# A change to a kernel

A Trainium2 kernel in raw Bass for eight cores. Each change is traced through the code before it is run; then its result is given, and at the end why.

## The inputs

From the reference program:

~~~python
kernel_name = 'mk_macaron_d1_jaxref_1024_1c3033'
def setup_inputs(seed: int = 0):
    np.random.seed(seed)
    _w = jnp.asarray
    def _L0_attn_setup():
        import jax, jax.numpy as jnp
        import numpy as np
        D_MODEL = 1024
        N_HEADS = 16
        D_HEAD = D_MODEL // N_HEADS
        SEQ = 4096
        BATCH = 1
        key = jax.random.key(seed)
        kx, kq, kk, kv, ko = jax.random.split(key, 5)
        scale = (1.0 / D_MODEL) ** 0.5
        return {'x': jax.random.normal(kx, (BATCH, SEQ, D_MODEL), dtype=jnp.float32), 'W_Q': jax.random.normal(kq, (D_MODEL, D_MODEL), dtype=jnp.float32) * scale, 'W_K': jax.random.normal(kk, (D_MODEL, D_MODEL), dtype=jnp.float32) * scale, 'W_V': jax.random.normal(kv, (D_MODEL, D_MODEL), dtype=jnp.float32) * scale, 'W_o': jax.random.normal(ko, (D_MODEL, D_MODEL), dtype=jnp.float32) * scale}
    _L0_attn_in = _L0_attn_setup()
    def _L0_ffn_setup():
        import jax, jax.numpy as jnp
        import numpy as np
        B, S, D, E = (4, 4096, 1024, 8)
        key = jax.random.key(seed)
        k1, k2, k3, k4, k5 = jax.random.split(key, 5)
        scale = 1.0 / np.sqrt(D)
        return {'x': jax.random.normal(k1, (B, S, D), dtype=jnp.float32), 'Wg': jax.random.normal(k2, (D, D), dtype=jnp.float32) * scale, 'bg': jnp.zeros((D,), dtype=jnp.float32), 'We': jax.random.normal(k3, (E, D, D), dtype=jnp.float32) * scale, 'be': jnp.zeros((E, D), dtype=jnp.float32)}
    _L0_ffn_in = _L0_ffn_setup()
    _d = {
        "L0_attn_x": _L0_attn_in["x"],
        "L0_attn_W_Q": _L0_attn_in["W_Q"],
        "L0_attn_W_K": _L0_attn_in["W_K"],
        "L0_attn_W_V": _L0_attn_in["W_V"],
        "L0_attn_W_o": _L0_attn_in["W_o"],
        "L0_ffn_Wg": _L0_ffn_in["Wg"],
        "L0_ffn_bg": _L0_ffn_in["bg"],
        "L0_ffn_We": _L0_ffn_in["We"],
        "L0_ffn_be": _L0_ffn_in["be"],
    }
    _x0 = _d["L0_attn_x"]
    _d["L0_attn_x"] = jax.random.normal(jax.random.fold_in(jax.random.key(seed), 1), (4, 4096, 1024), dtype=_x0.dtype)
    del _x0
    return _d
~~~

## The kernel

This version passes the check below. Parts that the changes do not touch are left out, as marked.

~~~python
import contextlib
import numpy as np
import concourse.bass as bass
import concourse.mybir as mybir
from concourse.bass_utils import run_bass_kernel_spmd
from concourse.bass_core_rust import IndirectOffsetOnAxis
F32 = mybir.dt.float32
BF16 = mybir.dt.bfloat16
U32 = mybir.dt.uint32
AX = mybir.AxisListType.X
AF = mybir.ActivationFunctionType
ALU = mybir.AluOpType
B, S, D, H, DH, E = 4, 4096, 1024, 16, 64, 8
NT = S // 128
NOWN = NT // 2
EXP_SHIFT = 20.0
LN_EPS = 1e-5
NEG_BIG = -1e30
SKIP = 65536
def build_masks(role):
    k = np.arange(128)[:, None]
    q = np.arange(128)[None, :]
    tri = np.where(k > q, NEG_BIG, 0.0)
    blk = np.full((128, 128), NEG_BIG if role == 0 else 0.0)
    return np.ascontiguousarray(np.concatenate([tri, blk], axis=1).astype(np.float32))
class Program:
    def __init__(self, nc):
        self.nc = nc
        self.parts = []
        self.sems = []
        self.end = nc.alloc_semaphore("phase_end")
        self.clear = nc.alloc_semaphore("phase_clear")
    def sem(self, name):
        s = self.nc.alloc_semaphore(name)
        self.sems.append(s)
        return s
    def phase(self, sp, pe, act, dve, pool):
        self.parts.append((sp, pe, act, dve, pool, self.sems))
        for s in self.sems:
            self.nc.release_semaphore(s)
        self.sems = []
    def run(self, e, which):
        for i, part in enumerate(self.parts):
            part[which](e)
            e.drain().then_inc(self.end, 1)
            e.wait_ge(self.end, 5 * (i + 1))
            if which == 4:
                for s in part[5]:
                    e.sem_clear(s)
                e.drain().then_inc(self.clear, 1)
            e.wait_ge(self.clear, i + 1)
def build_program():
    nc = bass.Bass("TRN2", target_bir_lowering=False)
    def din(name, shape):
        return nc.dram_tensor(name, shape, F32, kind="ExternalInput").ap()
    def scratch(name, shape, dt=F32):
        return nc.dram_tensor(name, shape, dt, kind="Internal").ap()
    x_in = din("x_in", [S, D])
    wg_in = din("wg_in", [D, D])
    bg_b = din("bg_b", [128, D])
    we_rows = din("we_rows", [E * 512, 2 * D])
    be_in = din("be_in", [E, D])
    wq_in = din("wq_in", [D, D])
    wk_in = din("wk_in", [D, D])
    wv_in = din("wv_in", [D, D])
    wo_in = din("wo_in", [D, D])
    mask_in = din("mask_in", [128, 256])
    out_d = nc.dram_tensor("out_d", [NOWN * 128, D], F32, kind="ExternalOutput").ap()
    we_d = scratch("we_d", [E * 512, 4 * D], BF16)
    x1_d = scratch("x1_d", [S, D])
    x2_d = scratch("x2_d", [NOWN * 128, D])
    kh_d = scratch("kh_d", [8, 128, S], BF16)
    kl_d = scratch("kl_d", [8, 128, S], BF16)
    qh_d = scratch("qh_d", [8, 128, NOWN * 128], BF16)
    ql_d = scratch("ql_d", [8, 128, NOWN * 128], BF16)
    v_d = scratch("v_d", [H, 128, NT * 128], BF16)
    def const(name, a):
        return nc.inline_tensor(np.ascontiguousarray(a, dtype=np.float32), name=name).ap()
    ident32 = const("ident32", np.eye(128))
    sconst_c = const("sconst_c", np.stack([np.full(128, LN_EPS), np.full(128, -EXP_SHIFT)], 1))
    ones_c = const("ones_c", np.ones((128, 128)))
    before_c = const("before_c", np.triu(np.ones((128, 128)), 1))
    iota_c_c = const("iota_c_c", np.broadcast_to(np.arange(128), (128, 128)))
    steps_c = const("steps_c", np.broadcast_to(128 * np.arange(48), (128, 48)))
    iota_s_c = const("iota_s_c", np.broadcast_to(np.arange(48), (128, 48)))
    iota_p_c = const("iota_p_c", np.arange(128).reshape(128, 1))
    first32_c = const("first32_c", np.broadcast_to((np.arange(128) % 32 == 0)[:, None], (128, 64)))
    tokno_c = const("tokno_c", np.arange(NT)[None, :] * 128 + np.arange(128)[:, None] + 1)
    A = nc.alloc_sbuf_tensor
    sconst = A("sconst", [128, 2], F32)
    id32 = A("id32", [128, 128], F32)
    maskf = A("maskf", [128, 256], F32)
    maskb = A("maskb", [128, 256], BF16)
    idb = A("idb", [128, 128], BF16)
    first32 = A("first32", [128, 64], F32)
    quarter = A("quarter", [128, 128], BF16)
    bg_sb = A("bg_sb", [128, D], F32)
    ones128 = A("ones128", [128, 128], F32)
    before128 = A("before128", [128, 128], F32)
    iota_c = A("iota_c", [128, 128], F32)
    steps = A("steps", [128, 48], F32)
    iota_s = A("iota_s", [128, 48], F32)
    iota_p = A("iota_p", [128, 1], F32)
    tokno = A("tokno", [128, NT], F32)
    PS = [nc.alloc_psum_tensor(f"ps{i}", [128, 1024], F32) for i in range(4)]
    eps_ap = sconst[:, 0:1]
    shift_ap = sconst[:, 1:2]
    prog = Program(nc)
    def sem(name):
        return prog.sem(name)
    def sems(name, n):
        return [prog.sem(f"{name}{i}") for i in range(n)]
    def pool_sems(name, n):
        return [nc.alloc_semaphore(f"{name}{i}") for i in range(n)]
    def phase_consts():
        s_cst = sem("cst")
        consts = [(id32, ident32), (sconst, sconst_c), (bg_sb, bg_b), (maskf, mask_in),
                  (ones128, ones_c), (before128, before_c), (iota_c, iota_c_c),
                  (steps, steps_c), (iota_s, iota_s_c), (iota_p, iota_p_c), (tokno, tokno_c), (first32, first32_c)]
        def sp(e):
            for sb, src in consts:
                e.dma_start(out=sb[:], in_=src).then_inc(s_cst, 16)
        def dve(e):
            e.wait_ge(s_cst, 16 * len(consts))
            e.tensor_copy(out=idb[:], in_=id32[:])
            e.tensor_copy(out=maskb[:], in_=maskf[:])
            e.memset(quarter[:, 0:32], 1.0)
            e.memset(quarter[:, 32:128], 0.0)
        def none(e):
            pass
        prog.phase(sp, none, none, dve, none)
    def phase_ffn(tag, src_d, dst_d, ntiles, split):
        ntok = ntiles * 128
        nb = ntiles + E - 1
        fs = contextlib.ExitStack()
        def T(name, shape, dt=F32):
            return fs.enter_context(nc.sbuf_tensor(tag + name, shape, dt))
        wg = T("wg", [128, 8 * D])
        we = T("we", [128, 16 * D], BF16)
        beb = T("beb", [128, D])
        xt = [T(f"xt{i}", [128, D]) for i in range(3)]
        xln = [T(f"xln{i}", [128, D]) for i in range(2)]
        xT = [T(f"xT{i}", [128, D]) for i in range(2)]
        lg = [T(f"lg{i}", [128, D]) for i in range(2)]
        exps = T("exps", [128, D], BF16)
        bns = [T(f"bns{i}", [128, 12]) for i in range(2)]
        mv = T("mv", [128, ntiles * 2])
        lnvar = T("lnvar", [128, ntiles])
        sume = T("sume", [128, ntiles])
        rec = T("rec", [128, ntiles])
        mx8 = [T(f"mx8{i}", [128, 8]) for i in range(2)]
        nmx = [T(f"nmx{i}", [128, 1]) for i in range(2)]
        mi8 = [T(f"mi8{i}", [128, 8], U32) for i in range(2)]
        eu = [T(f"eu{i}", [128, 1], U32) for i in range(2)]
        ef = [T(f"ef{i}", [128, 1]) for i in range(2)]
        oh = T("oh", [128, ntiles * 8])
        cnt = T("cnt", [128, (ntiles + 1) * 8])
        val = T("val", [128, ntiles * 4])
        cmp_e = T("cmpe", [128, 8 * ntiles])
        tl = T("tl", [128, 8])
        end = T("end", [128, 8])
        base = T("base", [128, 8])
        place = T("place", [128, ntiles * 8])
        slot = T("slot", [128, ntiles])
        ge = T("ge", [128, ntiles * (nb + 1)])
        toh = T("toh", [128, ntiles * nb])
        sdiv = T("sdiv", [128, ntiles])
        pmod = T("pmod", [128, ntiles])
        cmp_b = T("cmpb", [128, nb * 8])
        eb = T("eb", [128, nb])
        same = T("same", [128, nb])
        bsel = T("bsel", [128, nb])
        wsel = T("wsel", [128, nb])
        bidx = T("bidx", [128, nb], U32)
        widx = [T(f"widx{g}", [128, nb], U32) for g in range(4)]
        poh = [T(f"poh{i}", [128, 128]) for i in range(2)]
        tval = [T(f"tval{i}", [128, nb * 4]) for i in range(2)]
        gidx = T("gidx", [128, nb], U32)
        gfl = T("gfl", [128, nb])
        empty = T("empty", [128, nb])
        sfl = T("sfl", [128, nb])
        sidx = T("sidx", [128, nb], U32)
        stat = T("stat", [128, nb * 4])
        xg = [T(f"xg{i}", [128, D]) for i in range(4)]
# ... lines 185 to 189 left out
        def v3(t, b):
            return t[:].rearrange("p (a b) -> p a b", b=b)
# ... lines 192 to 195 left out
        def g(name):
            return sem(tag + "_" + name)
        s_wg = sems(tag + "_wg", 4)
        s_x = sems(tag + "_x", 3)
# ... lines 200 to 206 left out
        w_hi, w_lo = g("whi"), g("wlo")
        w_out = pool_sems(tag + "_wout", 2) if split else None
        e_xl = g("exl")
        e_xn, e_tp, e_xT, e_mm, e_ad, e_rl, e_fi = [g("e" + n) for n in ("xn", "tp", "xT", "mm", "ad",
                                                                          "rl", "fi")]
        def sp(e):
            def x_load(t):
                if t >= 3:
                    e.wait_ge(s_xn, t - 2)
                e.dma_start(out=xt[t % 3][:], in_=src_d[t * 128:(t + 1) * 128, :]).then_inc(s_x[t % 3], 16)
            def w_load(j):
                if j >= 2:
                    e.wait_ge(w_lo, j - 1)
                e.dma_start(out=wst[j % 2], in_=we_rows[j * 128:(j + 1) * 128, :]).then_inc(w_in[j % 2], 16)
            x_load(0)
            for q in range(4):
                e.dma_start(out=wg[:, q * 2048:(q + 1) * 2048].rearrange("p (c d) -> p c d", c=2),
                            in_=wg_in[q * 256:(q + 1) * 256, :].rearrange(
                                "(c p) d -> p c d", p=128)).then_inc(s_wg[q], 16)
            for t in range(1, ntiles):
                x_load(t)
                if split:
                    w_load(t - 1)
            if split:
                w_load(ntiles - 1)
        def pe(e):
            def gate_transposes(t):
                e.wait_ge(s_xn, t + 1)
                if t >= 2:
                    e.wait_ge(s_xT, t - 1)
                for c in range(8):
                    ins = e.transpose(out=PS[t % 2][:, c * 128:(c + 1) * 128],
                                      in_=xln[t % 2][:, c * 128:(c + 1) * 128], identity=id32[:])
                ins.then_inc(s_tp, 1)
# ... lines 241 to 253 left out
            def route():
                e.wait_ge(s_c, ntiles + 1)
                e.wait_ge(s_xT, ntiles)
                e.matmul(PS[0][:, 512:520], ones128[:], cnt3[:, ntiles, :], start=True, stop=True)
                e.matmul(PS[0][:, 0:ntiles * 8], before128[:], oh[:], start=True, stop=False)
                e.matmul(PS[0][:, 0:ntiles * 8], ones128[:], cnt[:, 0:ntiles * 8], start=False,
                         stop=True).then_inc(s_rt, 1)
                for t in range(ntiles):
                    e.wait_ge(s_po, t + 1)
                    e.wait_ge(s_tv, t + 1)
                    e.matmul(PS[1][:, 0:nb * 4], poh[t % 2][:], tval[t % 2][:], start=(t == 0),
                             stop=(t == ntiles - 1)).then_inc(s_om, 1)
            def tile_transposes(s):
                e.wait_ge(e_xn, s + 1)
                if s == 0:
                    e.wait_ge(s_ro, 1)
                if s == 1:
                    e.wait_ge(s_gi, 1)
                if s >= 2:
                    e.wait_ge(e_xl, s - 1)
                for c in range(8):
                    ins = e.transpose(out=PS[s % 2][:, c * 128:(c + 1) * 128],
                                      in_=xe[s % 2][:, c * 128:(c + 1) * 128], identity=id32[:])
                ins.then_inc(e_tp, 1)
# ... lines 278 to 307 left out
        def act(e):
            def deviation(t):
                e.wait_ge(s_ag, t + 1)
                e.activation(out=lnvar[:, t:t + 1], in_=mv[:, 2 * t + 1:2 * t + 2], func=AF.Ln,
                             bias=eps_ap).then_inc(s_lv, 1)
                e.wait_ge(s_lv, t + 1)
                e.activation(out=val3[:, t, 3:4], in_=lnvar[:, t:t + 1], func=AF.Exp,
                             scale=-0.5).then_inc(s_rs, 1)
            def gate_copy(t):
                e.wait_ge(s_tp, t + 1)
                if t >= 2:
                    e.wait_ge(s_gm, t - 1)
                e.activation(out=xT[t % 2][:], in_=PS[t % 2][:], func=AF.Copy).then_inc(s_xT, 1)
            def gate_exp(t):
                e.wait_ge(s_ng, t + 1)
                if t >= 1:
                    e.wait_ge(s_se, t)
                e.activation(out=exps[:], in_=lg[t % 2][:], func=AF.Exp, bias=nmx[t % 2][:],
                             accum_out=sume[:, t:t + 1]).then_inc(s_se, 1)
            def tile_copy(s):
                e.wait_ge(e_tp, s + 1)
                if s >= 2:
                    e.wait_ge(e_mm, 4 * (s - 1))
                e.activation(out=eh[s % 2][:], in_=PS[s % 2][:], func=AF.Copy).then_inc(e_xT, 1)
            def tile_relu(s):
                e.wait_ge(e_ad, s + 1)
                if s >= 2:
                    e.wait_ge(e_sc[s % 2], 16 * (s // 2))
                e.activation(out=ho[s % 2][:], in_=PS[2 + s % 2][:], func=AF.Relu,
                             scale=stat3[:, s, 1:2]).then_inc(e_rl, 1)
            def weight_high(j):
                e.wait_ge(w_in[j % 2], 16 * (j // 2 + 1))
                if j >= 2:
                    e.wait_ge(w_out[j % 2], 16 * (j // 2))
                e.activation(out=wpt[j % 2][:, 0:2048], in_=wst[j % 2], func=AF.Copy).then_inc(w_hi, 1)
            deviation(0)
            deviation(1)
            gate_copy(0)
            for t in range(ntiles):
                if t + 2 < ntiles:
                    deviation(t + 2)
                if t + 1 < ntiles:
                    gate_copy(t + 1)
                if split:
                    weight_high(t)
                gate_exp(t)
            tile_copy(0)
            for s in range(nb):
                if s + 1 < nb:
                    tile_copy(s + 1)
                tile_relu(s)
        def dve(e):
# ... lines 360 to 374 left out
            def gate_choice(t):
# ... lines 376 to 397 left out
                e.wait_ge(s_ef, t + 1)
                e.tensor_single_scalar(out=oh3[:, t, :], in_=iota_s[:, 0:8], scalar=ef[b][:],
                                       op=ALU.is_equal).then_inc(s_oh, 1)
                e.wait_ge(s_oh, t + 1)
                e.wait_ge(s_c, t + 1)
                e.tensor_add(out=cnt3[:, t + 1, :], in0=cnt3[:, t, :], in1=oh3[:, t, :]).then_inc(s_c, 1)
            def route():
                e.wait_ge(s_se, ntiles)
                e.tensor_copy(out=val3[:, :, 0], in_=tokno[:, 0:ntiles])
                e.tensor_copy(out=val3[:, :, 2], in_=mv3[:, :, 0])
                e.reciprocal(out=rec[:], in_=sume[:]).then_inc(s_ro, 1)
                e.wait_ge(s_rt, 1)
                e.tensor_tensor(out=v3(cmp_e, ntiles),
                                in0=PS[0][:, 512:520].unsqueeze(2).broadcast_to([128, 8, ntiles]),
                                in1=steps[:, 0:ntiles].unsqueeze(1).broadcast_to([128, 8, ntiles]),
                                op=ALU.is_gt).then_inc(s_ro, 1)
                e.wait_ge(s_ro, 2)
                e.tensor_scalar_mul(out=val3[:, :, 1], in0=rec[:], scalar1=0.5)
                e.tensor_reduce(out=tl[:], in_=v3(cmp_e, ntiles), axis=AX, op=ALU.add).then_inc(s_ro, 1)
                e.wait_ge(s_ro, 3)
                e.tensor_tensor_scan(out=end[:], data0=tl[:], data1=tl[:], initial=0.0, op0=ALU.add,
                                     op1=ALU.bypass).then_inc(s_ro, 1)
                e.wait_ge(s_ro, 4)
                e.tensor_tensor(out=v3(cmp_b, 8), in0=end[:].unsqueeze(1).broadcast_to([128, nb, 8]),
                                in1=iota_s[:, 0:nb].unsqueeze(2).broadcast_to([128, nb, 8]), op=ALU.is_le)
                e.tensor_sub(out=base[:], in0=end[:], in1=tl[:]).then_inc(s_ro, 1)
                e.wait_ge(s_ro, 5)
# ... lines 425 to 435 left out
                e.tensor_copy(out=bidx[:], in_=bsel[:])
                e.tensor_scalar(out=wsel[:], in0=bsel[:], scalar1=512.0, scalar2=iota_p[:, 0:1],
                                op0=ALU.mult, op1=ALU.add).then_inc(s_ro, 1)
                e.wait_ge(s_ro, 10)
# ... lines 440 to 442 left out
                e.scalar_tensor_tensor(out=v3(place, 8),
                                       in0=base[:].unsqueeze(1).broadcast_to([128, ntiles, 8]),
                                       scalar=128.0,
                                       in1=PS[0][:, 0:ntiles * 8].rearrange("p (a b) -> p a b", b=8),
# ... lines 447 to 452 left out
                e.tensor_tensor(out=ge3[:, :, 0:nb + 1],
                                in0=slot[:].unsqueeze(2).broadcast_to([128, ntiles, nb + 1]),
                                in1=steps[:, 0:nb + 1].unsqueeze(1).broadcast_to([128, ntiles, nb + 1]),
                                op=ALU.is_ge).then_inc(s_ro, 1)
                e.wait_ge(s_ro, 14)
# ... lines 458 to 463 left out
                for t in range(ntiles):
# ... lines 465 to 468 left out
                    e.tensor_tensor(out=v3(tval[t % 2], 4),
                                    in0=toh3[:, t, :].unsqueeze(2).broadcast_to([128, nb, 4]),
                                    in1=val3[:, t, :].unsqueeze(1).broadcast_to([128, nb, 4]),
                                    op=ALU.mult).then_inc(s_tv, 1)
                e.wait_ge(s_om, ntiles)
# ... lines 474 to 487 left out
            def tile_norm(s):
                e.wait_ge(e_x[s % 4], 16 * (s // 4 + 1))
                if s >= 2:
                    e.wait_ge(e_tp, s - 1)
                e.tensor_scalar(out=xe[s % 2][:], in0=xg[s % 4][:], scalar1=stat3[:, s, 2:3],
                                scalar2=stat3[:, s, 3:4], op0=ALU.subtract,
                                op1=ALU.mult).then_inc(e_xn, 1)
            def weight_low(j):
                e.wait_ge(w_hi, j + 1)
                e.tensor_sub(out=wpt[j % 2][:, 2048:4096], in0=wst[j % 2],
                             in1=wpt[j % 2][:, 0:2048]).then_inc(w_lo, 1)
            def tile_low(s):
                e.wait_ge(e_xT, s + 1)
                if s >= 2:
                    e.wait_ge(e_mm, 4 * (s - 1))
                e.tensor_sub(out=el[s % 2][:], in0=PS[s % 2][:], in1=eh[s % 2][:]).then_inc(e_xl, 1)
            def tile_sum(s):
                e.wait_ge(e_mm, 4 * (s + 1))
                e.wait_ge(e_b, 16 * (s + 1))
                e.tensor_add(out=PS[2 + s % 2][:], in0=PS[2 + s % 2][:], in1=beb[:]).then_inc(e_ad, 1)
                e.wait_ge(e_rl, s + 1)
                e.tensor_add(out=ho[s % 2][:], in0=ho[s % 2][:], in1=xg[s % 4][:]).then_inc(e_fi, 1)
# ... lines 510 to 528 left out
        def pool(e):
            def weights(s, q):
                if s >= 1:
                    e.wait_ge(e_mm, 4 * (s - 1) + q + 1)
                    e.wait_ge(e_w[q], 16 * s)
                e.indirect_dma_start(
                    out=we[:, q * 4096:(q + 1) * 4096], out_offset=None, in_=we_d,
                    in_offset=IndirectOffsetOnAxis(ap=widx[q][:, s:s + 1], axis=0),
                    bounds_check=last_row, oob_is_err=False).then_inc(e_w[q], 16)
            def bias(s):
                if s >= 1:
                    e.wait_ge(e_ad, s)
                e.indirect_dma_start(
                    out=beb[:], out_offset=None, in_=be_in,
                    in_offset=IndirectOffsetOnAxis(ap=bidx[:, s:s + 1], axis=0),
                    bounds_check=last_bias, oob_is_err=False).then_inc(e_b, 16)
            def rows(s):
                if s >= 4:
                    e.wait_ge(e_fi, s - 3)
                e.indirect_dma_start(
                    out=xg[s % 4][:], out_offset=None, in_=src_d,
                    in_offset=IndirectOffsetOnAxis(ap=gidx[:, s:s + 1], axis=0)).then_inc(e_x[s % 4], 16)
            def results(s):
                e.wait_ge(e_fi, s + 1)
                e.indirect_dma_start(
                    out=dst_d, out_offset=IndirectOffsetOnAxis(ap=sidx[:, s:s + 1], axis=0),
                    in_=ho[s % 2][:], in_offset=None, bounds_check=last_token,
                    oob_is_err=False).then_inc(e_sc[s % 2], 16)
            last_row, last_bias, last_token = [e.to_reg(n - 1) for n in (E * 512, E, ntok)]
# ... lines 558 to 587 left out
    def phase_kvq():
        fs = contextlib.ExitStack()
        def T(name, shape, dt=F32):
            return fs.enter_context(nc.sbuf_tensor("b" + name, shape, dt))
# ... lines 592 to 610 left out
        vb4 = vb[:].rearrange("p (h i c) -> p h i c", h=H, i=4)
        b_st, b_wh, b_wl = sems("b_st", 3), sem("b_wh"), sem("b_wl")
        b_x = sems("b_x", 3)
        b_bn, b_ag, b_lv, b_rs, b_xn = [sem("b_" + n) for n in ("bn", "ag", "lv", "rs", "xn")]
        b_tp, b_xh, b_xl = sem("b_tp"), sem("b_xh"), sem("b_xl")
        b_vm, b_vh, b_vl = sem("b_vm"), sem("b_vh"), sem("b_vl")
        b_om, b_oh, b_ol = sem("b_om"), sem("b_oh"), sem("b_ol")
        b_vs, b_ks, b_qs = pool_sems("b_store", 3)
        def sp(e):
            def x_load(t):
                if t >= 3:
                    e.wait_ge(b_xn, t - 2)
                e.dma_start(out=xt[t % 3][:], in_=x1_d[t * 128:(t + 1) * 128, :]).then_inc(b_x[t % 3], 16)
            for t in range(3):
                x_load(t)
            for j, (w, q) in enumerate(chunks):
                if j == 3:
                    x_load(3)
                if j >= 3:
                    e.wait_ge(b_wl, j - 2)
                e.dma_start(out=stage[:, (j % 3) * 2048:(j % 3) * 2048 + 2048].rearrange(
                                "p (c d) -> p c d", c=2),
                            in_=wsrc[w][q * 256:(q + 1) * 256, :].rearrange(
                                "(c p) d -> p c d", p=128)).then_inc(b_st[j % 3], 16)
            for t in range(4, NT):
                x_load(t)
        def pe(e):
            def transposes(t):
                e.wait_ge(b_xn, t + 1)
                if t >= 1:
                    e.wait_ge(b_xl, t)
                for c in range(8):
                    ins = e.transpose(out=PS[0][:, c * 128:(c + 1) * 128],
                                      in_=xln[t % 2][:, c * 128:(c + 1) * 128], identity=id32[:])
                ins.then_inc(b_tp, 1)
# ... lines 646 to 692 left out
        def act(e):
            def weight(j):
                w, q = chunks[j]
                e.wait_ge(b_st[j % 3], 16 * (j // 3 + 1))
                e.activation(out=wh[w][:, q * 2048:(q + 1) * 2048],
                             in_=stage[:, (j % 3) * 2048:(j % 3) * 2048 + 2048],
                             func=AF.Copy).then_inc(b_wh, 1)
            def deviation(t):
                e.wait_ge(b_ag, t + 1)
                e.activation(out=lnvar[:, t:t + 1], in_=mv[:, 2 * t + 1:2 * t + 2], func=AF.Ln,
                             bias=eps_ap).then_inc(b_lv, 1)
                e.wait_ge(b_lv, t + 1)
                e.activation(out=rs[:, t:t + 1], in_=lnvar[:, t:t + 1], func=AF.Exp,
                             scale=-0.5).then_inc(b_rs, 1)
            def x_high(t):
                g, i = t // 4, t % 4
                e.wait_ge(b_tp, t + 1)
                if g >= 2:
                    e.wait_ge(b_om, 16 * (g - 1))
                e.activation(out=xh[g % 2][:, i * 1024:(i + 1) * 1024], in_=PS[0][:],
                             func=AF.Copy).then_inc(b_xh, 1)
            def v_high(t):
                g, i = t // 4, t % 4
                e.wait_ge(b_vm, t + 1)
                if i == 0 and g >= 1:
                    e.wait_ge(b_vs, 16 * g)
                e.activation(out=vb4[:, :, i, 0:64],
                             in_=PS[1 + t % 2][:].rearrange("p (h c) -> p h c", c=64),
                             func=AF.Copy).then_inc(b_vh, 1)
            def out_high(g, c8, own):
                n = g * 16 + c8 + 8 * own
                e.wait_ge(b_om, n + 1)
                if c8 == 0 and g >= 1:
                    e.wait_ge(b_qs if own else b_ks, 32 * g)
                width = 256 if own else 512
                buf = qbh if own else kbh
                e.activation(out=buf[:, c8 * width:(c8 + 1) * width],
                             in_=PS[3][:, (n % 2) * 512:(n % 2) * 512 + width],
                             func=AF.Copy).then_inc(b_oh, 1)
            deviation(0)
            deviation(1)
# ... lines 734 to 758 left out
            def weight(j):
                w, q = chunks[j]
                e.wait_ge(b_wh, j + 1)
                cols = slice(q * 2048, (q + 1) * 2048)
                e.tensor_sub(out=wl[w][:, cols], in0=stage[:, (j % 3) * 2048:(j % 3) * 2048 + 2048],
                             in1=wh[w][:, cols]).then_inc(b_wl, 1)
# ... lines 765 to 778 left out
            def x_low(t):
                g, i = t // 4, t % 4
                e.wait_ge(b_xh, t + 1)
                if g >= 2:
                    e.wait_ge(b_om, 16 * (g - 1))
                cols = slice(i * 1024, (i + 1) * 1024)
                e.tensor_sub(out=xl[g % 2][:, cols], in0=PS[0][:], in1=xh[g % 2][:, cols]).then_inc(b_xl, 1)
            def v_low(t):
                i = t % 4
                e.wait_ge(b_vh, t + 1)
                e.tensor_sub(out=vb4[:, :, i, 64:128],
                             in0=PS[1 + t % 2][:].rearrange("p (h c) -> p h c", c=64),
                             in1=vb4[:, :, i, 0:64]).then_inc(b_vl, 1)
            def out_low(g, c8, own):
                n = g * 16 + c8 + 8 * own
                e.wait_ge(b_oh, n + 1)
                if c8 == 0 and g >= 1:
                    e.wait_ge(b_qs if own else b_ks, 32 * g)
                width = 256 if own else 512
                hi, lo = (qbh, qbl) if own else (kbh, kbl)
                cols = slice(c8 * width, (c8 + 1) * width)
                e.tensor_sub(out=lo[:, cols], in0=PS[3][:, (n % 2) * 512:(n % 2) * 512 + width],
                             in1=hi[:, cols]).then_inc(b_ol, 1)
            norm(0)
            norm(1)
            for t in range(4):
                x_low(t)
                weight(t)
                if t + 2 < 4:
                    norm(t + 2)
            for g in range(ng):
                for i in range(4):
                    if g == 0:
                        weight(4 + 2 * i)
                        weight(5 + 2 * i)
                    if i == 3 and g + 1 < ng:
                        norm(4 * (g + 1))
                    v_low(4 * g + i)
                for c8 in range(8):
                    if c8 % 2 == 1 and g + 1 < ng:
                        t = 4 * (g + 1) + c8 // 2
                        if c8 < 7:
                            norm(t + 1)
                        out_low(g, c8, 0)
                        x_low(t)
                    else:
                        out_low(g, c8, 0)
                for c8 in range(8):
                    out_low(g, c8, 1)
        def pool(e):
            for g in range(ng):
                e.wait_ge(b_vl, 4 * (g + 1))
                e.dma_start(out=v_d[:, :, g * 512:(g + 1) * 512].rearrange("h p c -> p h c"),
                            in_=vb[:].rearrange("p (h c) -> p h c", h=H)).then_inc(b_vs, 16)
                e.wait_ge(b_ol, 16 * g + 8)
                for src, dst in ((kbh, kh_d), (kbl, kl_d)):
                    e.dma_start(out=dst[:, :, g * 512:(g + 1) * 512].rearrange("c p t -> p c t"),
                                in_=src.rearrange("p (c t) -> p c t", c=8)).then_inc(b_ks, 16)
                e.wait_ge(b_ol, 16 * g + 16)
                for src, dst in ((qbh, qh_d), (qbl, ql_d)):
                    e.dma_start(out=dst[:, :, g * 256:(g + 1) * 256].rearrange("c p t -> p c t"),
                                in_=src.rearrange("p (c t) -> p c t", c=8)).then_inc(b_qs, 16)
            e.wait_ge(b_vs, 16 * ng)
            e.wait_ge(b_ks, 32 * ng)
            e.wait_ge(b_qs, 32 * ng)
        prog.phase(sp, pe, act, dve, pool)
    def phase_attention(attT, wo_sb):
        fs = contextlib.ExitStack()
        def T(name, shape, dt=F32):
            return fs.enter_context(nc.sbuf_tensor("a" + name, shape, dt))
        NQ = NOWN * 128
        k2 = [T(f"k2{i}", [128, S], BF16) for i in range(2)]
        qh = [T(f"qh{i}", [128, NQ], BF16) for i in range(2)]
        ql = [T(f"ql{i}", [128, NQ], BF16) for i in range(2)]
        v2 = [T(f"v2{i}", [128, NT * 128], BF16) for i in range(2)]
        p32 = [T(f"p32{i}", [128, 1024]) for i in range(3)]
        ph = [T(f"ph{i}", [128, 1024], BF16) for i in range(6)]
        pl = [T(f"pl{i}", [128, 1024], BF16) for i in range(6)]
        ssum = T("ssum", [128, 512])
        lnr = T("lnr", [64, 512])
        rec = T("rec", [64, 512])
        olow = T("olow", [64, 512])
        osum = T("osum", [64, 512])
        fs.close()
        a_k, a_q, a_v = sems("a_k", 2), sems("a_q", 2), sems("a_v", 2)
        a_wo = sem("a_wo")
        a_s, a_p, a_h0, a_h1, a_pl = [sem("a_" + n) for n in ("s", "p", "h0", "h1", "pl")]
        a_o, a_ps, a_ss = sem("a_o"), sem("a_ps"), sem("a_ss")
        a_r, a_lr, a_rc, a_ol, a_os, a_at = [sem("a_" + n) for n in ("r", "lr", "rc", "ol", "os", "at")]
        pairs = [(h, w, m) for h in range(H) for w in range(4) for m in range(4 * w + 4)]
        number = {u: n for n, u in enumerate(pairs)}
        ended = {n: h * 4 + w for n, (h, w, m) in enumerate(pairs) if m == 4 * w + 3}
        last = {(h, w): number[(h, w, 4 * w + 3)] for h in range(H) for w in range(4)}
        def first_col(w, m):
            return max(0, m - 4 * w) * 128
        def cols(t, w, m):
            return t[:].rearrange("p (b q) -> p b q", b=2)[:, :, first_col(w, m):512]
        def out_ps(g):
            return PS[2][:, (g % 2) * 512:(g % 2) * 512 + 512]
        def sum_ps(g):
            return PS[3][:, (g % 2) * 512:(g % 2) * 512 + 512]
        def sp(e):
            def head(h):
                b, c, r = h % 2, h // 2, (h % 2) * 64
                if h >= 2:
                    e.wait_ge(a_o, last[(h - 2, 3)] + 1)
                for i, src in enumerate((kh_d, kl_d)):
                    e.dma_start(out=k2[b][i * 64:(i + 1) * 64, :], in_=src[c, r:r + 64, :]).then_inc(a_k[b], 16)
                for buf, src in ((qh, qh_d), (ql, ql_d)):
                    for i in range(2):
                        e.dma_start(out=buf[b][i * 64:(i + 1) * 64, :],
                                    in_=src[c, r:r + 64, :]).then_inc(a_q[b], 16)
                e.dma_start(out=v2[b][:], in_=v_d[h]).then_inc(a_v[b], 16)
            head(0)
            head(1)
            e.dma_start(out=wo_sb[:].rearrange("p (c d) -> p c d", c=8),
                        in_=wo_in.rearrange("(c p) d -> p c d", p=128)).then_inc(a_wo, 16)
            for h in range(2, H):
                head(h)
            e.wait_ge(a_wo, 16)
        def pe(e):
            def scores(n):
                h, w, m = pairs[n]
                b, c0 = h % 2, first_col(w, m)
                if (w, m) == (0, 0):
                    e.wait_ge(a_k[b], 32 * (h // 2 + 1))
                    e.wait_ge(a_q[b], 64 * (h // 2 + 1))
                if n >= 2:
                    e.wait_ge(a_p, n - 1)
                for j in range(2):
                    o = PS[n % 2][:, j * 512 + c0:j * 512 + 512]
                    keys = k2[b][:, (2 * m + j) * 128:(2 * m + j + 1) * 128]
                    e.matmul(o, keys, qh[b][:, w * 512 + c0:w * 512 + 512], start=True, stop=False)
                    if m >= 4 * w:
                        e.matmul(PS[n % 2][:, j * 512 + c0:j * 512 + c0 + 128], idb[:],
                                 maskb[:, j * 128:(j + 1) * 128], start=False, stop=False,
                                 skip_group_check=True)
                    ins = e.matmul(o, keys, ql[b][:, w * 512 + c0:w * 512 + 512], start=False, stop=True)
                ins.then_inc(a_s, 1)
            def values(n):
                h, w, m = pairs[n]
                g, c0 = h * 4 + w, first_col(w, m)
                e.wait_ge(a_pl, n + 1)
                if m == 0:
                    if w == 0:
                        e.wait_ge(a_v[h % 2], 16 * (h // 2 + 1))
                    if g >= 2:
                        e.wait_ge(a_os, g - 1)
                for j in range(2):
                    v = v2[h % 2][:, (2 * m + j) * 128:(2 * m + j + 1) * 128]
                    o = out_ps(g)[:, c0:512]
                    e.matmul(o, v, ph[n % 6][:, j * 512 + c0:j * 512 + 512], start=(m == 0 and j == 0),
                             stop=False, skip_group_check=True)
                    ins = e.matmul(o, v, pl[n % 6][:, j * 512 + c0:j * 512 + 512], start=False,
                                   stop=(m == 4 * w + 3 and j == 1), skip_group_check=True)
                ins.then_inc(a_o, 1)
            def part_sums(n):
                h, w, m = pairs[n]
                g, c0 = h * 4 + w, first_col(w, m)
                if m == 0 and g >= 2:
                    e.wait_ge(a_lr, g - 1)
                for i, (buf, j) in enumerate(((ph, 0), (ph, 1), (pl, 0), (pl, 1))):
                    moving = buf[n % 6][:, j * 512 + c0:j * 512 + 512]
                    if m == 0 and i == 0:
                        ins = e.matmul(sum_ps(g)[:, c0:512], quarter[:], moving, start=True, stop=False,
                                       skip_group_check=True)
                    else:
                        ins = e.matmul(sum_ps(g)[i * 32:i * 32 + 32, c0:512], quarter[:, 0:32], moving,
                                       start=False, stop=(m == 4 * w + 3), tile_position=(0, i * 32),
                                       skip_group_check=True)
                return ins
            def row_sums(g):
                e.wait_ge(a_ss, g + 1)
                e.matmul(sum_ps(g)[0:64, :], first32[:, 0:64], ssum[:], start=True, stop=True).then_inc(a_r, 1)
            scores(0)
            scores(1)
            for n in range(len(pairs) + 6):
                if n + 2 < len(pairs):
                    scores(n + 2)
                if 0 <= n - 2 < len(pairs):
                    values(n - 2)
                    if n % 2 == 1:
                        part_sums(n - 3)
                        part_sums(n - 2).then_inc(a_ps, 1)
                if n - 5 in ended:
                    row_sums(ended[n - 5])
        def act(e):
            def exps(n):
                h, w, m = pairs[n]
                e.wait_ge(a_s, n + 1)
                if n >= 3:
                    e.wait_ge(a_pl, n - 2)
                    e.wait_ge(a_h0, n - 2)
                    e.wait_ge(a_h1, n - 2)
                e.activation(out=cols(p32[n % 3], w, m), in_=cols(PS[n % 2], w, m), func=AF.Exp,
                             scale=0.125, bias=shift_ap).then_inc(a_p, 1)
            def high(n):
                h, w, m = pairs[n]
                c0 = first_col(w, m)
                e.wait_ge(a_p, n + 1)
                if n >= 6:
                    e.wait_ge(a_ps, (n - 6) // 2 + 1)
                e.activation(out=ph[n % 6][:, c0:512], in_=p32[n % 3][:, c0:512],
                             func=AF.Copy).then_inc(a_h0, 1)
            def sums(g):
                e.wait_ge(a_ps, (last[(g // 4, g % 4)] + 1) // 2)
                if g >= 1:
                    e.wait_ge(a_r, g)
                e.activation(out=ssum[:], in_=sum_ps(g), func=AF.Copy).then_inc(a_ss, 1)
            def finish(g):
                e.wait_ge(a_r, g + 1)
                if g >= 1:
                    e.wait_ge(a_rc, g)
                e.activation(out=lnr[:], in_=sum_ps(g)[0:64, :], func=AF.Ln).then_inc(a_lr, 1)
                e.wait_ge(a_o, last[(g // 4, g % 4)] + 1)
                if g >= 1:
                    e.wait_ge(a_os, g)
                e.activation(out=olow[:], in_=out_ps(g)[64:128, :], func=AF.Copy).then_inc(a_ol, 1)
                e.wait_ge(a_lr, g + 1)
                if g >= 1:
                    e.wait_ge(a_at, g)
                e.activation(out=rec[:], in_=lnr[:], func=AF.Exp, scale=-1.0).then_inc(a_rc, 1)
            exps(0)
            for n in range(len(pairs) + 7):
                if n + 1 < len(pairs):
                    exps(n + 1)
                if n < len(pairs):
                    high(n)
                if n - 3 in ended:
                    sums(ended[n - 3])
                if n - 6 in ended:
                    finish(ended[n - 6])
        def dve(e):
            def parts(n):
                h, w, m = pairs[n]
                e.wait_ge(a_p, n + 1)
                if n >= 6:
                    e.wait_ge(a_ps, (n - 6) // 2 + 1)
                c0 = first_col(w, m)
                e.tensor_copy(out=ph[n % 6][:, 512 + c0:1024],
                              in_=p32[n % 3][:, 512 + c0:1024]).then_inc(a_h1, 1)
                e.wait_ge(a_h0, n + 1)
                e.wait_ge(a_h1, n + 1)
                e.tensor_sub(out=cols(pl[n % 6], w, m), in0=cols(p32[n % 3], w, m),
                             in1=cols(ph[n % 6], w, m)).then_inc(a_pl, 1)
            def finish(g):
                h, w = g // 4, g % 4
                r = (h % 2) * 64
                e.wait_ge(a_ol, g + 1)
                if g >= 1:
                    e.wait_ge(a_at, g)
                e.tensor_add(out=osum[:], in0=out_ps(g)[0:64, :], in1=olow[:]).then_inc(a_os, 1)
                e.wait_ge(a_os, g + 1)
                e.wait_ge(a_rc, g + 1)
                q0 = (h // 2) * NQ + w * 512
                e.tensor_mul(out=attT[r:r + 64, q0:q0 + 512], in0=osum[:], in1=rec[:]).then_inc(a_at, 1)
            for n in range(len(pairs) + 8):
                if n < len(pairs):
                    parts(n)
                if n - 7 in ended:
                    finish(ended[n - 7])
        def none(e):
            pass
        prog.phase(sp, pe, act, dve, none)
    def phase_out(attT, wo_sb):
        fs = contextlib.ExitStack()
        def T(name, shape, dt=F32):
            return fs.enter_context(nc.sbuf_tensor("o" + name, shape, dt))
        x1b = [T(f"x1{i}", [128, D]) for i in range(2)]
        x2b = [T(f"x2{i}", [128, D]) for i in range(2)]
        fs.close()
        o_mm, o_ad = sem("o_mm"), sem("o_ad")
        o_x, o_s = sems("o_x", 2), pool_sems("o_s", 2)
        def sp(e):
            for j in range(NOWN):
                b = j % 2
                if j >= 2:
                    e.wait_ge(o_ad, j - 1)
                e.dma_start(out=x1b[b][:], in_=x1_d[2 * j * 128:(2 * j + 1) * 128, :]).then_inc(o_x[b], 16)
        def pe(e):
            for j in range(NOWN):
                b = j % 2
                if j >= 2:
                    e.wait_ge(o_ad, j - 1)
                for n in range(2):
                    for c in range(8):
                        ins = e.matmul(PS[b][:, n * 512:(n + 1) * 512],
                                       attT[:, c * 2048 + j * 128:c * 2048 + (j + 1) * 128],
                                       wo_sb[:, c * 1024 + n * 512: c * 1024 + n * 512 + 512],
                                       start=(c == 0), stop=(c == 7))
                ins.then_inc(o_mm, 1)
        def dve(e):
            for j in range(NOWN):
                b = j % 2
                e.wait_ge(o_x[b], 16 * (j // 2 + 1))
                e.wait_ge(o_mm, j + 1)
                if j >= 2:
                    e.wait_ge(o_s[b], 16 * (j // 2))
                e.tensor_add(out=x2b[b][:], in0=x1b[b][:], in1=PS[b][:]).then_inc(o_ad, 1)
        def pool(e):
            for j in range(NOWN):
                b = j % 2
                e.wait_ge(o_ad, j + 1)
                e.dma_start(out=x2_d[j * 128:(j + 1) * 128, :], in_=x2b[b][:]).then_inc(o_s[b], 16)
            for b in range(2):
                e.wait_ge(o_s[b], 16 * (NOWN // 2))
        def none(e):
            pass
        prog.phase(sp, pe, none, dve, pool)
    phase_consts()
    phase_ffn("fa", x_in, x1_d, NT, True)
    phase_kvq()
    with contextlib.ExitStack() as kept:
        attT = kept.enter_context(nc.sbuf_tensor("attT", [128, 8 * NOWN * 128], F32))
        wo_sb = kept.enter_context(nc.sbuf_tensor("wo_sb", [128, 8 * D], F32))
        phase_attention(attT, wo_sb)
        phase_out(attT, wo_sb)
    phase_ffn("fb", x2_d, out_d, NOWN, False)
    with nc.Block() as block:
        @block.sync
        def _(e):
            prog.run(e, 0)
        @block.tensor
        def _(e):
            prog.run(e, 1)
        @block.scalar
        def _(e):
            prog.run(e, 2)
        @block.vector
        def _(e):
            prog.run(e, 3)
        @block.gpsimd
        def _(e):
            prog.run(e, 4)
    return nc
def stage_inputs(inputs):
# ... lines 1115 to 1122 left out
    bev = np.asarray(inputs["L0_ffn_be"], np.float32)
    bg_bc = np.ascontiguousarray(np.broadcast_to(bgv[None, :], (128, D)))
    we_rows = np.ascontiguousarray(
        we.reshape(E, 4, 2, 128, D).transpose(0, 1, 3, 2, 4).reshape(E * 512, 2 * D))
# ... lines 1127 to 1142 left out
def gather_output(results):
    out = np.empty((B, S, D), np.float32)
    for c in range(8):
        b, r = c // 2, c % 2
        sh = np.asarray(results[c]["out_d"]).reshape(NOWN, 128, D)
        for j in range(NOWN):
            g = 2 * j + r
            out[b, g * 128:(g + 1) * 128, :] = sh[j]
    return out
def kernel(**inputs):
    nc = build_program()
    in_maps = stage_inputs(inputs)
    res = run_bass_kernel_spmd(nc, in_maps, core_ids=list(range(8)))
    return gather_output(res.results)
~~~

## The check

Each version is built for the chip and then run in the instruction-level simulator with its race detector on. The run must end, and the outputs must be finite and agree with the reference within bounds. A version can fail by a data race, a semaphore race, a deadlock, NaN or inf, wrong values, a read of memory that it has not written, or a refusal by the build. The simulator fills memory that was never written with NaN and refuses most reads of bytes that still belong to an earlier tile.

## Change 1, to the kernel above

~~~diff
--- before.py
+++ after.py
@@ -84,7 +84,6 @@
     steps_c = const("steps_c", np.broadcast_to(128 * np.arange(48), (128, 48)))
     iota_s_c = const("iota_s_c", np.broadcast_to(np.arange(48), (128, 48)))
     iota_p_c = const("iota_p_c", np.arange(128).reshape(128, 1))
-    first32_c = const("first32_c", np.broadcast_to((np.arange(128) % 32 == 0)[:, None], (128, 64)))
     tokno_c = const("tokno_c", np.arange(NT)[None, :] * 128 + np.arange(128)[:, None] + 1)
     A = nc.alloc_sbuf_tensor
     sconst = A("sconst", [128, 2], F32)
@@ -92,7 +91,6 @@
     maskf = A("maskf", [128, 256], F32)
     maskb = A("maskb", [128, 256], BF16)
     idb = A("idb", [128, 128], BF16)
-    first32 = A("first32", [128, 64], F32)
     quarter = A("quarter", [128, 128], BF16)
     bg_sb = A("bg_sb", [128, D], F32)
     ones128 = A("ones128", [128, 128], F32)
@@ -116,7 +114,7 @@
         s_cst = sem("cst")
         consts = [(id32, ident32), (sconst, sconst_c), (bg_sb, bg_b), (maskf, mask_in),
                   (ones128, ones_c), (before128, before_c), (iota_c, iota_c_c),
-                  (steps, steps_c), (iota_s, iota_s_c), (iota_p, iota_p_c), (tokno, tokno_c), (first32, first32_c)]
+                  (steps, steps_c), (iota_s, iota_s_c), (iota_p, iota_p_c), (tokno, tokno_c)]
         def sp(e):
             for sb, src in consts:
                 e.dma_start(out=sb[:], in_=src).then_inc(s_cst, 16)
@@ -855,7 +853,9 @@
         ph = [T(f"ph{i}", [128, 1024], BF16) for i in range(6)]
         pl = [T(f"pl{i}", [128, 1024], BF16) for i in range(6)]
         ssum = T("ssum", [128, 512])
-        lnr = T("lnr", [64, 512])
+        half = T("half", [64, 512])
+        total = T("total", [32, 512])
+        lnr = T("lnr", [32, 512])
         rec = T("rec", [64, 512])
         olow = T("olow", [64, 512])
         osum = T("osum", [64, 512])
@@ -863,7 +863,7 @@
         a_k, a_q, a_v = sems("a_k", 2), sems("a_q", 2), sems("a_v", 2)
         a_wo = sem("a_wo")
         a_s, a_p, a_h0, a_h1, a_pl = [sem("a_" + n) for n in ("s", "p", "h0", "h1", "pl")]
-        a_o, a_ps, a_ss = sem("a_o"), sem("a_ps"), sem("a_ss")
+        a_o, a_ps, a_ss, a_hf = sem("a_o"), sem("a_ps"), sem("a_ss"), sem("a_hf")
         a_r, a_lr, a_rc, a_ol, a_os, a_at = [sem("a_" + n) for n in ("r", "lr", "rc", "ol", "os", "at")]
         pairs = [(h, w, m) for h in range(H) for w in range(4) for m in range(4 * w + 4)]
         number = {u: n for n, u in enumerate(pairs)}
@@ -936,7 +936,7 @@
                 h, w, m = pairs[n]
                 g, c0 = h * 4 + w, first_col(w, m)
                 if m == 0 and g >= 2:
-                    e.wait_ge(a_lr, g - 1)
+                    e.wait_ge(a_ss, g - 1)
                 for i, (buf, j) in enumerate(((ph, 0), (ph, 1), (pl, 0), (pl, 1))):
                     moving = buf[n % 6][:, j * 512 + c0:j * 512 + 512]
                     if m == 0 and i == 0:
@@ -947,12 +947,9 @@
                                        start=False, stop=(m == 4 * w + 3), tile_position=(0, i * 32),
                                        skip_group_check=True)
                 return ins
-            def row_sums(g):
-                e.wait_ge(a_ss, g + 1)
-                e.matmul(sum_ps(g)[0:64, :], first32[:, 0:64], ssum[:], start=True, stop=True).then_inc(a_r, 1)
             scores(0)
             scores(1)
-            for n in range(len(pairs) + 6):
+            for n in range(len(pairs) + 2):
                 if n + 2 < len(pairs):
                     scores(n + 2)
                 if 0 <= n - 2 < len(pairs):
@@ -960,8 +957,6 @@
                     if n % 2 == 1:
                         part_sums(n - 3)
                         part_sums(n - 2).then_inc(a_ps, 1)
-                if n - 5 in ended:
-                    row_sums(ended[n - 5])
         def act(e):
             def exps(n):
                 h, w, m = pairs[n]
@@ -989,7 +984,7 @@
                 e.wait_ge(a_r, g + 1)
                 if g >= 1:
                     e.wait_ge(a_rc, g)
-                e.activation(out=lnr[:], in_=sum_ps(g)[0:64, :], func=AF.Ln).then_inc(a_lr, 1)
+                e.activation(out=lnr[:], in_=total[:], func=AF.Ln).then_inc(a_lr, 1)
                 e.wait_ge(a_o, last[(g // 4, g % 4)] + 1)
                 if g >= 1:
                     e.wait_ge(a_os, g)
@@ -997,7 +992,8 @@
                 e.wait_ge(a_lr, g + 1)
                 if g >= 1:
                     e.wait_ge(a_at, g)
-                e.activation(out=rec[:], in_=lnr[:], func=AF.Exp, scale=-1.0).then_inc(a_rc, 1)
+                e.activation(out=rec[0:32, :], in_=lnr[:], func=AF.Exp, scale=-1.0)
+                e.activation(out=rec[32:64, :], in_=lnr[:], func=AF.Exp, scale=-1.0).then_inc(a_rc, 1)
             exps(0)
             for n in range(len(pairs) + 7):
                 if n + 1 < len(pairs):
@@ -1032,9 +1028,18 @@
                 e.wait_ge(a_rc, g + 1)
                 q0 = (h // 2) * NQ + w * 512
                 e.tensor_mul(out=attT[r:r + 64, q0:q0 + 512], in0=osum[:], in1=rec[:]).then_inc(a_at, 1)
+            def bands(g):
+                e.wait_ge(a_ss, g + 1)
+                e.tensor_add(out=half[:], in0=ssum[0:64, :], in1=ssum[64:128, :]).then_inc(a_hf, 1)
+                e.wait_ge(a_hf, g + 1)
+                if g >= 1:
+                    e.wait_ge(a_lr, g)
+                e.tensor_add(out=total[:], in0=half[0:32, :], in1=half[32:64, :]).then_inc(a_r, 1)
             for n in range(len(pairs) + 8):
                 if n < len(pairs):
                     parts(n)
+                if n - 4 in ended:
+                    bands(ended[n - 4])
                 if n - 7 in ended:
                     finish(ended[n - 7])
         def none(e):
~~~

### Trace

1. The diff, hunk by hunk.
 - `first32_c`, `first32` and its entry in `consts` are deleted; the `s_cst` target follows `len(consts)`, now 11.
 - SBUF tiles: `half` [64, 512] and `total` [32, 512] are new; `lnr` shrinks to [32, 512]. All are F32.
 - New semaphore `a_hf`.
 - `part_sums`: the wait at `m == 0` goes from `a_lr` to `a_ss`, guarding the PS[3] banks.
 - `row_sums` (wait on `a_ss`, matmul into `sum_ps(g)[0:64, :]`, increment of `a_r`) is removed, and the PE loop ends at `len(pairs) + 2`.
 - ACT `finish`: Ln reads `total`; `rec` is written in two halves from `lnr`.
 - DVE: new `bands(g)` at `n - 4 in ended`, with two `tensor_add` and increments of `a_hf` and `a_r`.

2. Constants. The printed use of `first32` was in `row_sums`, which is gone. `e.wait_ge(s_cst, 16 * len(consts))` becomes 176, matching eleven DMAs of 16. This closes on the printed lines.

3. Space, per partition.
 - Kept tensors: attT 65536, wo_sb 32768.
 - Attention tiles: k2 16384, qh 8192, ql 8192, v2 16384, p32 12288, ph 12288, pl 12288. The seven [.., 512] F32 tiles ssum, half, total, lnr, rec, olow and osum take 14336.
 - That is 198656. The constants add 8716 (bg_sb 4096, maskf 1024, five of 512, two of 256, the small ones 524).
 - 207372 stands against about 208 KiB, so about 5,400 bytes remain. It fits.

4. Is the arithmetic still the row sum? At `m == 0`, i = 0, `quarter` has ones in columns 0:32 and zeros in 32:128. Partitions 0-31 therefore get the ph, j=0 sums and 32-127 get zeros. Later matmuls add with `quarter[:, 0:32]` into band i. Every row of a band thus holds the same partial sum. `half` rows 0-31 are band0 + band2 and rows 32-63 are band1 + band3; `total` is all four bands in each of 32 rows. `rec[0:32]` and `rec[32:64]` then hold the reciprocal on 64 rows, as `tensor_mul` with `osum[:]` needs. The values are right as mathematics.

5. PSUM reuse. For g = 2, `part_sums` waits `a_ss` >= 1, which is `sums(0)` having copied bank 0 of PS[3]. No later printed reader of `sum_ps` remains, since Ln now reads `total`. For the last group, g = 63, it waits 62, which is `sums(61)` on the same bank. The weaker wait covers the last reader.

6. Reuse of `ssum`, `half`, `total`, `lnr`.
 - `sums(g)` waits `a_r` >= g. That increment comes from the second add of `bands(g-1)`, which followed `e.wait_ge(a_hf, ...)`, so the read of `ssum` had ended.
 - The first add of `bands(g)` overwrites `half`. Its `a_ss` >= g+1 implies that ACT saw `a_r` >= g, so the earlier read of `half` had completed.
 - `total` is overwritten after `a_lr` >= g, the Ln of group g-1.
 - The Ln of group g overwrites `lnr` after `a_rc` >= g. That increment sits on the second Exp of the previous group; ScalarE is strict FIFO, and the first Exp is issued ahead of it. The following `a_at` wait covers the DVE read of `rec`.
 Every buffer has its guard.

7. Could the new waits form a cycle? Take E = 3, g = 0.
 - PE issues `part_sums(3).then_inc(a_ps, 1)` at n = 5, giving `a_ps` = 2. ACT's `sums(0)` at n = 6 waits for (3 + 1) // 2 = 2.
 - DVE's `bands(0)` runs at n = 7 after `parts(7)`. That needs `high(7)` on ACT's trip 7, after `sums(0)`.
 - ACT's trip 7 needs `a_pl` 6 for `exps(8)`, given by DVE's trip 5.
 - ACT's `finish(0)` is at n = 9, after `bands(0)`; DVE's `finish(0)` is at n = 10.
 - For the shortest gap of 4 trips, `bands(g)` waits `a_lr` from ACT's trip E-4+6 = E+2, earlier than DVE's trip E+4.
 - Last: E = 639, with 640 pairs. PE's final trip is n = 641, odd, which runs `values(639)` and `part_sums(638)`, `part_sums(639)`. ACT and DVE reach 645 and 646, as their loops to 646 and 647 allow. No cycle.

8. Operand rules for ACT. `rec[32:64, :]` is written from `lnr[:]`, which starts at partition 0. There is one SBUF tensor input with an immediate scale, at quadrant starts 0 and 32, so no pair of inputs has to agree. `total` and `lnr` are written whole before they are read.

9. Operand rules for the new VectorE adds. The first is `in0=ssum[0:64, :], in1=ssum[64:128, :]`. Both are SBUF tensor inputs; their start partitions are 0 and 64. The second is `in0=half[0:32, :], in1=half[32:64, :]`, starts 0 and 32. Is that allowed? The Trainium skill's page "VectorE: DVE Perf Modes" states that the compiler back end compares the start partitions of the SBUF inputs of `tensor_tensor` and refuses the instruction with NCC_IBIR297 when they differ. An add of two tensors is a `tensor_tensor`. Neither input here lies in PSUM, so nothing takes the pair out of the comparison.

10. Does any printed old line have this form? DVE's `finish` adds `out_ps(g)[0:64, :]`, in PSUM, to `olow[:]`, which starts at partition 0; ACT first moves rows 64:128 down with the Copy into `olow`. `tensor_mul` reads `osum` and `rec`, both from partition 0; only its output starts at r. `parts` uses all 128 partitions. The printed code therefore never gives VectorE two SBUF inputs with different starts, and `bands` is new in this.

11. Beyond the refusal, the same page counts such an instruction among those that can hang a later VectorE instruction. `bands` waits on `a_hf` after the first add. After the second, a following DVE instruction may come with no wait on it. That would matter only if the kernel were built.

12. Weighing. Values, buffer reuse, waits and space close. The one fault is static: two adds whose SBUF inputs start at partitions 0 and 64, and at 0 and 32. The check builds each version for the chip, so the refusal would be met before any instruction runs. The forecast is a build refusal; what uncertainty remains is whether this build applies that comparison.

Verdict before the run: the build refuses it (chance of passing: 6 in 100).

### Result

The version failed with a data race.

~~~text
RaceCondition: Serialization hazard (Vector (DVE) instruction with SBUF inputs in different quadrants then Vector (DVE) read through the second SBUF read interface): the earlier instruction is DVE instruction #1025 and engine DVE is only synchronized with DVE instructions through #1024 when the current instruction issues; the earlier instruction's two SBUF tensor inputs start in different quadrants (groups of 32 partitions), the current one has two SBUF tensor inputs or may run in a two-port perf mode (trn2: and reads a quadrant of the earlier one's second input), and the engine does not wait until it is empty before any instruction after the earlier one, the current one included: it can hang.
Earlier instruction:
I-30837 : DVE TensorTensor out=[dt.float32@atotal_set:[[512, 32], [1, 512]]] in=[dt.float32@ahalf_set:[[512, 32], [1, 512]], dt.float32@ahalf_set+16384:[[512, 32], [1, 512]]] op=AluOpType.add  update:S[a_r]++1
Current instruction:
I-30840 : DVE TensorCopy out=[dt.bfloat16@aph2_set+512:[[1024, 128], [1, 512]]] in=[dt.float32@ap322_set+512:[[1024, 128], [1, 512]]]  update:S[a_h1]++1
~~~

## Trying a fix

Step 11 found it. DVE #1025 is the second add of `bands(0)`, half at 0 and 32. #1024 is the first, covered by `a_hf`. The `TensorCopy` is `parts(8)`, whose waits on `a_p` and `a_ps` cover neither add. A wait on `a_r` must follow the second add.

~~~diff
--- before.py
+++ after.py
@@ -1036,4 +1036,5 @@
                     e.wait_ge(a_lr, g)
                 e.tensor_add(out=total[:], in0=half[0:32, :], in1=half[32:64, :]).then_inc(a_r, 1)
+                e.wait_ge(a_r, g + 1)
             for n in range(len(pairs) + 8):
                 if n < len(pairs):
~~~

Only the second add of `bands` raises `a_r`, once per group, so g + 1 is reached when that add completes and no cycle can form. The first add already has its `a_hf` wait. Space and values stay as traced. The run reached the simulator, so the refusal forecast in step 9 did not come first; a later comparison of start partitions, or a fault hidden behind this one, is the remaining risk. Chance of passing: 90 in 100.

The patched version passed the check.

The run confirms that the wait on `a_r` closes the reported hazard; the patched version was not run on a chip. It cures the fault and keeps both adds. It gives up overlap between the second add and the next VectorE instruction. "A wait on `a_r` must follow" is too strong: an explicit DRAIN between the two, or inputs of the second add that start in one quadrant, would also keep them clear of the hang clause.

## Why change 1 failed

The rule that decides is the hang clause of the Trainium skill's page "VectorE: DVE Perf Modes". A VectorE instruction whose two SBUF inputs start in different quadrants exposes a later one that reads a shared quadrant through the second interface, unless a wait on the earlier one or a DRAIN intervenes, or an instruction after it, the later one included, is held. Here nothing is held. The copy has source and destination in SBUF and an even count, so it may run in a two-port mode, and it covers all 128 partitions, the second add's second input's quadrant (32 to 63) among them. Before the change `row_sums` made this sum on TensorE. On a trn2 chip the clause predicts a possible hang (not run).

The trace in hindsight. Step 9 reports the page correctly, but the trace let the NCC_IBIR297 refusal decide the forecast for this build. The failing version reached the race detector, and the patched version keeps both adds and passes, so that refusal was not met here.

Step 11 had the real mechanism: "After the second, a following DVE instruction may come with no wait on it". It then set it aside as mattering "only if the kernel were built" and never ran the case.

The printed loop settles it. `bands` is called on trip n when `n - 4 in ended`, and `finish` on the same trip only if `n - 7 in ended` too. The ends lie at multiples of 4 apart, so both never hold. The next VectorE instruction is therefore the `tensor_copy` of `parts(n + 1)`, while pairs remain. Applying the hang and hold clauses to that copy would have shown the exposure.

Step 12 inherits the error: it says that the waits close and that the one fault is static, while a wait after the second add is missing. The counts in steps 3, 5 and 7 recount correctly.

To carry over. When a change adds a VectorE instruction with two SBUF inputs that start in different quadrants, find the next VectorE instructions and check whether one reads the second input's quadrant through the second interface before a wait on the added one, a DRAIN or a held instruction; a reader that is itself held is not exposed. Do not let a presumed build refusal end that check.
